# A change to a kernel

A Trainium2 kernel in raw Bass. Each change is traced through the code before it is run; then its result is given, and at the end why.

## The inputs

The reference program's inputs, by name, type and shape:

~~~text
L0_attn_x: float32 [1, 4096, 256]
L0_attn_rms_w: float32 [256]
L0_attn_W_in: float32 [256, 1024]
L0_attn_conv_w: float32 [512, 1, 4]
L0_attn_conv_b: float32 [512]
L0_attn_W_x: float32 [512, 544]
L0_attn_W_dt: float32 [512, 512]
L0_attn_A_log: float32 [512, 16]
L0_attn_W_out: float32 [512, 256]
L0_ffn_w1: float32 [8, 256, 704]
L0_ffn_w3: float32 [8, 256, 704]
L0_ffn_w2: float32 [8, 704, 256]
~~~

## The kernel

This version passes the check below. Parts that the changes do not touch are left out, as marked.

~~~python
import concourse.bass as bass
from concourse import mybir
from contextlib import ExitStack
f32 = mybir.dt.float32
bf16 = mybir.dt.bfloat16
ALU = mybir.AluOpType
ACT = mybir.ActivationFunctionType
def mamba_moe_layer(nc, x, rms_w, W_in, conv_w, conv_b, W_x, W_dt, A_log, W_out, w1, w3, w2, out):
    T, D = x.shape[1], x.shape[2]
    DI, N = A_log.shape
    TAPS = conv_w.shape[2]
    E, _, FF = w1.shape
    P = 128
    TC = T // E
    NT = TC // P
    KD = D // P
    ND = DI // P
    HALO = TAPS - 1
    NG = 2
    GPD = N // NG
    Q = ND * GPD
    NS = Q * NG
    RING = 4
# ... lines 24 to 26 left out
    SG = 4
    SQ = SG // NG
    DVE_BU = tuple(q for q in range(Q) if q % GPD in (0, 2, 4, 6, 7))
    POOL_BU = tuple(q for q in range(Q) if q not in DVE_BU)
# ... lines 31 to 36 left out
    with ctx:
# ... lines 38 to 41 left out
        def sem(name):
            return ctx.enter_context(nc.semaphore(name))
        b_all = sb("b_all", [P, N, TC])
        c_all = sb("c_all", [P, N, TC])
        ring = sb("ring", [P, RING, NG, TC])
        hc = sb("hc", [P, HC, NG, TC])
        dt_ = sb("dt_", [P, ND, TC])
        xs = sb("xs", [P, ND, TC])
# ... lines 50 to 69 left out
        cw = sb("cw", [P, ND, TAPS])
        cb = sb("cb", [P, ND])
# ... lines 72 to 89 left out
        wc_first = hb[:, 0:ND, :]
        wdt_ld = sres[:, :, :]
        ubank = pb("ubank")
# ... lines 93 to 96 left out
        PLAN = [
            (0, "front", "IN", 0, 1.2), (0, "front", "IN", 1, 1.4), (1, "front", "IN", 2, 2.2), (1, "front", "IN", 3, 2.4),
            (2, "front", "CV", 0, 4.2), (3, "front", "CV", 1, 5.2), (4, "back", "YT", 3, 5.4), (4, "front", "CV", 2, 6.2),
            (5, "front", "CV", 3, 7.2), (6, "back", "M", 0, 8.3), (7, "back", "M", 1, 9.3), (10, "front", "RES", 0, 11.2),
            (10, "front", "RES", 1, 11.4), (10, "front", "RES", 2, 12.2), (11, "front", "RES", 3, 12.4), (12, "scan", "YT", 0, 14.4),
            (12, "front", "BC", 0, 14.2), (13, "front", "DT", 0, 18.3), (14, "back", "OXT", 0, 15.4), (16, "back", "GATE", 0, 17.2),
            (16, "back", "GATE", 1, 17.4), (17, "back", "GATE", 2, 18.2), (17, "back", "GATE", 3, 18.4), (18, "back", "GATE", 4, 19.2),
            (18, "back", "TAIL", 0, 23.5), (19, "back", "UP", 0, 21.3), (20, "scan", "YT", 1, 21.5), (20, "back", "UP", 1, 22.2),
            (21, "back", "UP", 2, 22.4), (21, "back", "UP", 3, 23.2), (22, "back", "UP", 4, 23.4), (23, "front", "DT", 1, 25.3),
            (24, "front", "DT", 2, 28.2), (25, "back", "DOWN", 0, 28.4), (27, "front", "DT", 3, 32.4), (28, "back", "DOWN", 1, 31.3),
# ... lines 107 to 122 stand in the diff
        LAST = [
            (2, "back", "YT", 3, 3.1), (2, "back", "YT", 4, 3.2), (3, "back", "OXT", 0, 5.0), (5, "back", "GATE", 0, 6.0),
            (5, "back", "TAIL", 0, 6.6), (6, "back", "UP", 0, 7.0), (7, "back", "GATE", 1, 8.0), (8, "back", "UP", 1, 9.0),
            (9, "back", "GATE", 2, 10.0), (10, "back", "UP", 2, 11.0), (11, "back", "GATE", 3, 12.0), (12, "back", "UP", 3, 13.0),
            (13, "back", "GATE", 4, 14.0), (14, "back", "UP", 4, 15.0), (15, "back", "DN", 0, 16.0), (16, "back", "DN", 1, 17.0),
            (17, "back", "DN", 2, 18.0), (18, "back", "DN", 3, 19.0)]
        BANKS = {"XT": KD, "OXT": KD}
        PLACE, made = {}, [0] * NB
        out_at = [-100.0] * NB
        def here(part, i):
            if part in ("late", "late x"):
# ... lines 134 to 138 left out
            return {"scan": 0 <= i < E, "back": i >= 1, "front": 0 <= i < E - 1, "next": 0 <= i < E - 2}[part], i
# ... lines 140 to 149 left out
        full = [sem(f"full{b}") for b in range(NB)]
        free = [sem(f"free{b}") for b in range(NB)]
# ... lines 152 to 159 left out
        def wait_full(e, i, name, k):
            b, n = PLACE[i, name, k]
            e.wait_ge(full[b], n)
            return gbank[b]
        def wait_read(e, i, name, k):
            b, n = PLACE[i, name, k]
            e.wait_ge(free[b], n)
# ... lines 167 to 171 left out
        def wait_dt(e, c, d):
            wait_read(e, c - 1, "DT", d)
        def filled(ins, i, name, k):
            ins.then_inc(full[PLACE[i, name, k][0]], 1)
        def read_out(ins, i, name, k):
            ins.then_inc(free[PLACE[i, name, k][0]], 1)
        class Event:
            def __init__(self, name, number):
                self.sem, self.number = sem("s_" + name), number
            def wait(self, e, c, j=None):
                n = c * self.number + (self.number if j is None else j)
                if n > 0:
                    e.wait_ge(self.sem, n)
            def by(self, ins):
                ins.then_inc(self.sem, 1)
        x_in, x1_in, w13_in, w2_in, stored, win_in, wc_in, bc_out = (Event(n, k) for n, k in (
            ("x_in", 16), ("x1_in", 16), ("w13_in", 64), ("w2_in", 32), ("stored", 16), ("win_in", 16), ("wc_in", 16), ("bc_out", 16)))
        b_in = [Event(f"b_in{g}", 16) for g in range(N // SG)]
# ... lines 190 to 196 left out
        xs_ok = Event("xs_ok", ND)
        soft = Event("soft", 3 * ND)
        u_ok = Event("u_ok", ND)
        ub_ok = Event("ub_ok", ND)
        sr_ok = Event("sr_ok", 1)
        bud_ok = Event("bud_ok", len(DVE_BU))
        bup_ok = Event("bup_ok", len(POOL_BU))
# ... lines 204 to 208 left out
        yv_ok = Event("yv_ok", ND)
        x1a_ok = Event("x1a_ok", NT)
        bn2_ok = Event("bn2_ok", 1)
        stats2 = Event("stats2", 1)
        scales2 = Event("scales2", 4)
        xn2_ok = Event("xn2_ok", NT)
        silu_ok = Event("silu_ok", 3)
# ... lines 216 to 225 stand in the diff
        def wait_all_bu(e, c, q):
            bup_ok.wait(e, c, before(POOL_BU, q))
            bud_ok.wait(e, c, before(DVE_BU, q))
# ... lines 229 to 235 stand in the diff
        s_wk = sem("s_wk")
        s_wb = sem("s_wb")
        s_wx = sem("s_wx")
        s_tr = sem("s_tr")
        s_pr = sem("s_pr")
        s_wc = sem("s_wc")
        s_cv = sem("s_cv")
        s_hc, s_ln, s_nm = sem("s_hc"), sem("s_ln"), sem("s_nm")
# ... lines 244 to 248 left out
        spare = (ubank, ybank, *ebank)
        FED = 2
# ... lines 251 to 253 left out
        def run(table, table0, last, group, always=False):
# ... lines 255 to 265 left out
        def _(e):
            def load_x(c):
                e.dma_start(xin[:, :, :], rows(x, c)).then_inc(x_in.sem, 16)
            def load_x1(c):
                e.dma_start(summed(c)[:, :, :], rows(x, c)).then_inc(x1_in.sem, 16)
            def load_w13(c):
                for j, w in enumerate((w1, w3)):
                    src = w[bass.ds(c, 1), :, :].rearrange("a (k p) f -> p (a k) f", p=P)
                    e.dma_start(w13[:, :, j, :], src[:, :, 0:FT * P]).then_inc(w13_in.sem, 16)
                    e.dma_start(w13t[:, :, j * FR:(j + 1) * FR], src[:, :, FT * P:FF]).then_inc(w13_in.sem, 16)
            def load_w2(c):
                e.dma_start(w2s[:, 0:FT, :], w2[bass.ds(c, 1), 0:FT * P, :].rearrange("a (k p) d -> p (a k) d", p=P)).then_inc(w2_in.sem, 16)
                e.dma_start(w2s[P - FR:P, FT:FT + 1, :], w2[bass.ds(c, 1), FT * P:FF, :].rearrange("a p d -> p a d")).then_inc(w2_in.sem, 16)
            load_x(0)
            e.dma_start(wx_ld, W_x.rearrange("(k p) n -> p k n", p=P)).then_inc(s_wx_in, 16)
            e.dma_start(win[:, :, :], W_in.rearrange("(k p) n -> p k n", p=P)).then_inc(win_in.sem, 16)
            e.dma_start(wdt_ld, W_dt.rearrange("(k p) n -> p k n", p=P)).then_inc(s_wdt_in, 16)
            wait_full(e, -2, "XT", KD - 1)
            load_x(1)
            def load_b(c, g):
                wait_all_bu(e, c - 1, Q - GPD + SQ * (g + 1))
                bc_out.wait(e, c)
                e.dma_start(b_all[:, SG * g:SG * (g + 1), :], bc_kept[SG * g:SG * (g + 1), :].unsqueeze(0).broadcast_to([P, SG, TC])
                            ).then_inc(b_in[g].sem, 16)
            def load_c(c, g):
                ch_ok.wait(e, c - 1, Q - GPD + SQ * (g + 1))
                e.dma_start(c_all[:, SG * g:SG * (g + 1), :], bc_kept[N + SG * g:N + SG * (g + 1), :].unsqueeze(0).broadcast_to([P, SG, TC])
                            ).then_inc(c_in[g].sem, 16)
            wait_read(e, -1, "BC", 0)
            e.dma_start(bc_kept[:, :], bc_s).then_inc(bc_out.sem, 16)
            load_b(0, 1)
            load_c(0, 0)
            load_b(0, 2)
            load_c(0, 1)
            load_b(0, 3)
# ... lines 301 to 306 stand in the diff
                wait_read(e, -1, "WC", k)
            e.dma_start(wc_kept[:, :], wc_first.rearrange("p a b -> p (a b)")).then_inc(s_wk, 16)
            e.dma_start(wout[:, :, :], W_out.rearrange("(k p) n -> p k n", p=P)).then_inc(s_wout_in, 16)
            load_x1(0)
            load_w13(0)
            load_w2(0)
            def iteration(i):
                if 0 < i < E:
                    load_c(i, N // SG - 1)
                if has_front(i):
                    wait_full(e, i, "RES", ND - 1)
                    e.wait_ge(s_wk, 32)
                    e.dma_start(w_a[:, :], wc_kept[:, :]).then_inc(wc_in.sem, 16)
                if has_next(i):
                    wait_full(e, i - 1, "XT", KD - 1)
# ... lines 322 to 324 left out
                if has_front(i):
                    wait_read(e, i, "BC", 0)
                    for g in range(N // SG):
                        b_in[g].wait(e, i)
                        c_in[g].wait(e, i)
                    e.dma_start(bc_kept[:, :], bc_s).then_inc(bc_out.sem, 16)
# ... lines 331 to 340 left out
                if has_next(i):
                    wait_full(e, i, "DT", ND - 1)
                    e.dma_start(w_a[:, :], win_kept[:, :]).then_inc(win_in.sem, 16)
# ... lines 344 to 346 left out
                if has_back(i):
# ... lines 348 to 350 left out
                    e.dma_start(rows(out, i - 1), x1[:, :, :]).then_inc(stored.sem, 16)
# ... lines 352 to 359 left out
            for b in range(NT):
                wait_read(e, E, "DN", b)
                e.dma_start(rows(out, E - 1)[:, b:b + 1, :], summed(E - 1)[:, b:b + 1, :]).then_inc(stored.sem, 16)
            e.wait_ge(stored.sem, (E - 1) * 16 + NT * 16)
        @block.gpsimd
        def _(e):
            made = [0]
            def step(ins):
                made[0] += 1
                ins.then_inc(s_id, 1)
                e.wait_ge(s_id, made[0])
# ... lines 371 to 381 left out
            def hand_on(c, i):
# ... lines 383 to 402 left out
            def u_of(d):
                def job(c, i):
                    wait_dt(e, c, d)
                    xs_ok.wait(e, c)
                    ub_ok.wait(e, c - 1, d + 1)
                    u_ok.by(e.tensor_tensor(u[:, d, :], dt_[:, d, :], xs[:, d, :], ALU.mult))
                return job
            def bu(c, q):
                d, n = q // GPD, q % GPD * NG
                u_ok.wait(e, c, d + 1)
                if d == 0 or (c, d) == (0, 1):
                    b_in[n // SG].wait(e, c)
                if c == 0 and before(POOL_BU, q) == before(POOL_BU, FED):
                    bup_ok.wait(e, 0, before(POOL_BU, FED))
                cb, qb = tile_before(c, q, RING)
                ch_ok.wait(e, cb, qb + 1)
                st_ok.wait(e, cb, qb // 2 + 1)
                bup_ok.by(e.tensor_tensor(ring[:, q % RING, :, :], b_all[:, n:n + NG, :],
                                          u[:, d, :].unsqueeze(1).broadcast_to([P, NG, TC]), ALU.mult))
            def group(c, q):
                n = q % GPD * NG
                if (c, q) == (E - 1, Q - 1):
                    h_ok.wait(e, c, NG * q + 1)
# ... lines 426 to 428 left out
                h_ok.wait(e, c, NG * (q + 1))
# ... lines 430 to 432 left out
                ch_ok.by(e.tensor_tensor(hc[:, q % HC, :, :], ring[:, q % RING, :, :], c_all[:, n:n + NG, :], ALU.mult))
                r = q + AHEAD
                if r < Q and r in POOL_BU:
                    bu(c, r)
                elif r >= Q and r - Q in POOL_BU and has_scan(c + 1):
                    bu(c + 1, r - Q)
            def back(c, i):
                stats2.wait(e, c)
                xn2_ok.wait(e, c - 1)
                scales2.by(e.tensor_tensor(st2[:, 2, :], mv2[:, :, 0], minus, ALU.mult))
                scales2.by(e.tensor_scalar(st2[:, 0, :], mv2[:, :, 1], 1.0, EPS, ALU.mult, ALU.add))
                scales2.wait(e, c, 2)
                scales2.by(e.tensor_tensor(st2[:, 1, :], st2[:, 0, :], mhalf[:, 0, :], ALU.pow))
                scales2.wait(e, c, 3)
                scales2.by(e.tensor_tensor(st2[:, 3, :], st2[:, 2, :], st2[:, 1, :], ALU.mult))
# ... lines 448 to 460 stand in the diff
        def _(e):
            def scale_in():
                e.wait_ge(s_rwl, 16)
                win_in.wait(e, 0)
                for k in range(KD):
                    e.tensor_scalar(win[:, k, :], win[:, k, :], rw[:, k:k + 1], None, ALU.mult).then_inc(s_rw, 1)
            def taps():
                for d in range(ND):
                    for k in range(TAPS - 1):
                        e.tensor_scalar(cdiag[:, d, k, :], ident[:, :], cw[:, d, k:k + 1], None, ALU.mult).then_inc(s_cd, 1)
            def weights_x():
                e.wait_ge(s_wx_in, 16)
                e.tensor_copy(wbc[:, :, :], wx_ld[:, :, DI:DI + W]).then_inc(s_wb, 1)
                for j in range(ND):
                    e.wait_ge(s_tr, j + 1)
                    e.tensor_copy(wxT[:, j, :], spare[j][:, :]).then_inc(s_wx, 1)
            def weights_c():
                e.wait_ge(s_wb, 1)
# ... lines 479 to 505 stand in the diff
                for b in range(NT):
                    last = e.bn_stats(tmp[:, b, :], src[:, b, :])
                first.by(last)
                first.wait(e, c)
                take()
                for b in range(NT):
                    last = e.bn_aggr(dst[:, b, :], tmp[:, b, :])
# ... lines 513 to 518 left out
            def dt_of(d):
                def job(c, i):
                    soft.wait(e, c, 3 * (d + 1))
                    e_ok.wait(e, c - 1, GPD * NG * (d + 1))
                    u_ok.wait(e, c - 1, d + 1)
                    bank = wait_full(e, i, "DT", d)
                    read_out(e.scalar_tensor_tensor(dt_[:, d, :], bank[:, :], 0.0, xpre[:, d, HALO:HALO + TC], ALU.max, ALU.add), i, "DT", d)
                return job
            def convolved(d):
                def job(c, i):
                    u_ok.wait(e, c - 1, d + 1)
                    bank = wait_full(e, i, "CV", d)
                    read_out(e.scalar_tensor_tensor(xs[:, d, :], xpre[:, d, HALO:HALO + TC], cw[:, d, HALO:TAPS], bank[:, :], ALU.mult, ALU.add),
                             i, "CV", d)
                return job
            def bu(c, q):
                d, n = q // GPD, q % GPD * NG
                ub_ok.wait(e, c, d + 1)
                if d == 0 or (c, d) == (0, 1):
                    b_in[n // SG].wait(e, c)
                cb, qb = tile_before(c, q, RING)
                ch_ok.wait(e, cb, qb + 1)
                st_ok.wait(e, cb, qb // 2 + 1)
# ... lines 542 to 551 stand in the diff
                                                 op0=ALU.mult, op1=ALU.add))
                if q + 1 < Q and q + 1 in DVE_BU:
                    bu(c, q + 1)
                elif q + 1 == Q and has_scan(c + 1):
                    bu(c + 1, 0)
            def gated(d):
                def job(c, i):
                    bank = wait_full(e, i, "YT", d)
                    sr_ok.wait(e, c)
                    read_out(e.tensor_tensor(sres[:, d, :], bank[:, :], sres[:, d, :], ALU.mult), i, "YT", d)
                return job
            def add_rows(name, t, ready):
                def job(c, i):
                    bank = wait_full(e, i, name, t)
                    ready.wait(e, c)
                    two = summed(c)[:, 2 * t:2 * t + 2, :]
                    read_out(e.tensor_tensor(two, two, bank[:, :].rearrange("p (b d) -> p b d", b=2), ALU.add), i, name, t)
# ... lines 569 to 575 left out
            def last_c(c, i):
                q, n = Q - 1, N - 1
                h_ok.wait(e, c, NG * Q)
                c_in[n // SG].wait(e, c)
                y_ok.wait(e, c, q + 1 - HC)
                e.tensor_tensor(hc[:, q % HC, 1, :], ring[:, q % RING, 1, :], c_all[:, n, :], ALU.mult).then_inc(s_hc, 1)
            def gated_last(c, i):
                sr_ok.wait(e, c)
                for t in range(2):
                    bank, two = wait_full(e, i, "YT", ND - 1 + t), slice(2 * t * P, 2 * (t + 1) * P)
                    read_out(e.tensor_tensor(sres[:, ND - 1, two], bank[:, two], sres[:, ND - 1, two], ALU.mult), i, "YT", ND - 1 + t)
            def normal_last(c, i):
                e.wait_ge(s_ln, 2)
                e.scalar_tensor_tensor(st2[:, 3, :], mv2[:, :, 0], -1.0, st2[:, 1, :], ALU.mult, ALU.mult).then_inc(s_nm, 1)
# ... lines 590 to 597 left out
            def hidden_last(c, i):
# ... lines 599 to 601 left out
                for f in range(FT):
                    wait_read(e, i, "GATE", f)
                    bank = wait_full(e, i, "UP", f)
                    read_out(e.tensor_tensor(hb[:, f, :], hb[:, f, :], bank[:, :], ALU.mult), i, "UP", f)
            def add_last(c, i):
                for b in range(NT):
                    bank, row = wait_full(e, i, "DN", b), summed(c)[:, b, :]
                    read_out(e.tensor_tensor(row, row, bank[:, 0:D], ALU.add), i, "DN", b)
            def hidden(f):
                def job(c, i):
                    silu_ok.wait(e, c, 2)
                    bank = wait_full(e, i, "UP", f)
                    read_out(e.tensor_tensor(hb[:, f, :], hb[:, f, :], bank[:, :], ALU.mult), i, "UP", f)
                return job
            def hidden_tail(c, i):
                silu_ok.wait(e, c, 3)
                bank = wait_full(e, i, "TAIL", 0)
                read_out(e.tensor_tensor(hb[FR:P, FT, :], hb[FR:P, FT, :], bank[FR:P, :], ALU.mult), i, "TAIL", 0)
            e.wait_ge(s_id, POOL_CONSTS)
            x_stats(0, -2)
# ... lines 622 to 637 stand in the diff
                     (20, "scan", gated(1)), (20, "back", hidden(0)), (21, "back", hidden(1)), (21, "back", hidden(2)),
# ... lines 639 to 646 stand in the diff
                    (2, "back", add_rows("M", 1, x1a_ok)), (3, "back", x1_stats), (4, "back", normal_last),
                    (5, "back", turned_last), (6, "back", hidden_last), (7, "back", add_last)]
            run(table, table0, last, group)
        @block.scalar
        def _(e):
            LOG_EXP = "natural_log_exp_and_others"
            e.dma_start(rw[:, :], rms_w.rearrange("(d p) -> p d", p=P), allow_slow_non_contiguous=True).then_inc(s_rwl, 16)
            e.dma_start(cw[:, :, :], conv_w.rearrange("(d p) a k -> p d (a k)", p=P)).then_inc(s_small, 16)
            e.dma_start(cb[:, :], conv_b.rearrange("(d p) -> p d", p=P), allow_slow_non_contiguous=True).then_inc(s_small, 16)
            e.dma_start(a_neg[:, :, :], A_log.rearrange("(d p) n -> p d n", p=P)).then_inc(s_small, 16)
            e.preload_act_table_set(LOG_EXP)
            e.wait_ge(s_id, POOL_CONSTS)
            def group(c, q):
                d = q // GPD
                wait_dt(e, c, d)
                for n in range(NG):
                    j = q * NG + n
                    h_ok.wait(e, c, j - 1)
                    k = q % GPD * NG + n
                    e_ok.by(e.activation(ebank[j % 2][:, :], dt_[:, d, :], ACT.Exp, scale=a_neg[:, d, k:k + 1]))
                if q % 2 == 0 and (q > 0 or c > 0):
                    cs, qs = tile_before(c, q, 2)
                    h_ok.wait(e, cs, NG * (qs + 2))
# ... lines 670 to 674 left out
            def u_bank(c, d):
                u_ok.wait(e, c, d + 1)
                bud_ok.wait(e, c, before(DVE_BU, d * GPD))
                ub_ok.by(e.activation(ubank[:, :], u[:, d, :], ACT.Copy))
            def move(name, k, i, dst, bias=None):
                bank = wait_full(e, i, name, k)
                if bias is None:
                    ins = e.activation(dst, bank[:, :], ACT.Copy)
                else:
                    ins = e.activation(dst, bank[:, :], ACT.Identity, bias=bias)
                read_out(ins, i, name, k)
            def normal(c, i):
                scales.wait(e, c)
                for b in range(NT):
                    xn_ok.by(e.activation(xin[:, b, :], xin[:, b, :], ACT.Identity,
                                          bias=st[:, 5, b:b + 1], scale=st[:, 2, b:b + 1]))
            def turned(name):
                def job(c, i):
                    for k in range(KD):
                        move(name, k, i, xT[:, k, :])
                return job
            def before_conv(*ds):
                def job(c, i):
                    for d in ds:
                        if c > 0:
                            wait_dt(e, c - 1, d)
                        move("IN", d, i, xpre[:, d, HALO:HALO + TC])
                return job
            def res(*ds):
                def job(c, i):
                    sr_ok.wait(e, c - 1)
                    for d in ds:
                        move("RES", d, i, sres_n[:, d, :])
                return job
            def silus(_, i):
                c = i + 1
                if has_front(i):
                    wait_read(e, i, "CV", ND - 1)
# ... lines 713 to 718 left out
                wait_read(e, i - 1, "RES", ND - 1)
# ... lines 720 to 723 left out
            def bc_read(c, i):
                bc_out.wait(e, c - 1)
                bank = wait_full(e, i, "BC", 0)
                read_out(e.activation(bc_s, bank[0:W, :], ACT.Copy), i, "BC", 0)
            def y_read(d):
                def job(c, i):
                    y_ok.wait(e, c, GPD * (d + 1))
                    if d > 0:
                        wait_full(e, c, "YT", d - 1)
                    elif c > 0:
                        wait_full(e, c, "YT", ND - 1)
                    yv_ok.by(e.activation(yt[:, :], ybank[:, :], ACT.Copy))
                return job
            def softplus(d):
                def job(c, i):
                    raw, part = wait_full(e, i, "DT", d), xpre[:, d, HALO:HALO + TC]
                    soft.by(e.activation(part, raw[:, :], ACT.Abs))
                    soft.wait(e, c, 3 * d + 1)
                    soft.by(e.activation(part, part, ACT.Exp, scale=-1.0))
                    soft.wait(e, c, 3 * d + 2)
                    soft.by(e.activation(part, part, ACT.Ln, bias=1.0))
                return job
            def first_u(c, i):
                u_bank(0, 0)
            def wc_rest(*ks):
                def job(c, i):
                    for k in ks:
                        bank = wait_full(e, i, "WC", k)
                        read_out(e.activation(wc_first[:, k, P:DI], bank[:, 0:DI - P], ACT.Copy), i, "WC", k)
                return job
            def residual(c, i):
                x1_in.wait(e, c)
                kept_ok.wait(e, c + 1, 1)
                for b in range(NT):
                    x1a_ok.by(e.activation(summed(c)[:, b, :], summed(c)[:, b, :], ACT.Identity,
                                           bias=kept[:, 1, 0, b:b + 1], scale=kept[:, 1, 1, b:b + 1]))
            def y_last(c, i):
                y_ok.wait(e, c, Q)
                wait_full(e, c, "YT", ND - 2)
# ... lines 763 to 765 left out
            def scales_last(c, i):
                stats2.wait(e, c)
                e.activation(st2[:, 0, :], mv2[:, :, 1], ACT.Ln, bias=consts[:, 5, 0:1]).then_inc(s_ln, 1)
                e.wait_ge(s_ln, 1)
                e.activation(st2[:, 1, :], st2[:, 0, :], ACT.Exp, scale=-0.5).then_inc(s_ln, 1)
# ... lines 771 to 780 left out
            def normal2(c, i):
                scales2.wait(e, c)
                for b in range(NT):
                    xn2_ok.by(e.activation(xn2[:, b, :], x1[:, b, :], ACT.Identity,
                                           bias=st2[:, 3, b:b + 1], scale=st2[:, 1, b:b + 1]))
            def gate(*fs):
                def job(c, i):
                    for f in fs:
                        move("GATE", f, i, hb[:, f, :])
                return job
            def tails(c, i):
                bank = wait_full(e, i, "TAIL", 0)
                silu_ok.by(e.activation(hb[FR:P, FT, :], bank[0:FR, :], ACT.Copy))
            def gate_silus(c, i):
                e.preload_act_table(ACT.Silu)
                wait_read(e, i, "GATE", FT - 1)
                silu_ok.by(e.activation(hb[:, 0:FT, :], hb[:, 0:FT, :], ACT.Silu))
                silu_ok.wait(e, c, 1)
                silu_ok.by(e.activation(hb[FR:P, FT, :], hb[FR:P, FT, :], ACT.Silu))
                e.preload_act_table_set(LOG_EXP)
            normal(0, -2)
            turned("XT")(0, -2)
            e.wait_ge(s_small, 48)
            e.activation(a_neg[:, :, :], a_neg[:, :, :], ACT.Exp).then_inc(s_an, 1)
            e.wait_ge(s_an, 1)
# ... lines 806 to 819 stand in the diff
                     (16, "front", softplus(0)), (17, "back", gate(0, 1)), (18, "back", gate(2, 3)), (19, "scan", y_read(1)),
                     (19, "back", gate(4)), (19, "back", tails), (20, "back", gate_silus), (23, "front", softplus(1)),
                     (26, "front", softplus(2)), (27, "scan", y_read(2)), (28, "next", normal), (30, "front", softplus(ND - 1)),
# ... lines 823 to 832 stand in the diff
            run(table, table0, last, group)
        @block.tensor
        def _(e):
            def product(out_ap, terms):
                for n, (a, b) in enumerate(terms):
                    last = e.matmul(out_ap, a, b, start=(n == 0), stop=(n == len(terms) - 1))
                return last
            def cols(n):
                return slice(n * P, (n + 1) * P)
            def weights_x():
                e.wait_ge(s_id, POOL_CONSTS)
# ... lines 844 to 848 left out
            def weights_c():
                e.wait_ge(s_wdt_in, 16)
                e.wait_ge(s_wx, ND)
                for k in range(ND):
                    last = product(ubank[:, cols(k)], [(wxT[:, j, cols(k)], wdt_ld[:, j, 0:P]) for j in range(ND)])
                last.then_inc(s_pr, 1)
# ... lines 855 to 857 left out
            def spread(n):
                if n == 0:
                    wait_read(e, -1, "BC", 0)
                bank = wait_free(e, -1, "SEL", n)
# ... lines 862 to 878 left out
            def y_turn(d):
                def job(c, i):
                    yv_ok.wait(e, c, d + 1)
                    bank = wait_free(e, i, "YT", d)
                    for b in range(NT):
                        last = e.transpose(bank[:, cols(b)], yt[:, cols(b)], ident[:, :])
                    filled(last, i, "YT", d)
                return job
            def y_last(c, i):
                for t in range(2):
                    yv_ok.wait(e, c, ND + t)
                    bank = wait_free(e, i, "YT", ND - 1 + t)
# ... lines 891 to 893 left out
            def project_ahead(t):
                def job(c, i):
                    e.wait_ge(s_wout_in, 16)
                    for k in range(ND - 1):
                        wait_read(e, c, "YT", k)
                    bank = wait_free(e, i, "M", t)
                    for b in range(2):
                        for k in range(ND - 1):
                            e.matmul(bank[:, b * D:(b + 1) * D], sres[:, k, cols(2 * t + b)], wout[:, k, :],
                                     start=(b == 0 and k == 0), stop=False, skip_group_check=True)
                return job
            def project_last(c, i):
                for t in range(2):
                    wait_read(e, i, "YT", ND - 1 + t)
# ... lines 908 to 920 left out
                def job(c, i):
                    bank, tok = wait_free(e, i, "DN", b), cols(b)
                    if b == 0:
                        w2_in.wait(e, c)
                        for f in range(FT - 1):
                            wait_read(e, i, "UP", f)
                        wait_read(e, i, "TAIL", 0)
                    for f in range(FT - 1):
                        e.matmul(bank[:, 0:D], hb[:, f, tok], w2s[:, f, :], start=(f == 0), stop=False)
                    e.matmul(bank[:, 0:D], hb[FR:P, FT, tok], w2s[FR:P, FT, :], start=False, stop=False)
                    if b == 0:
                        wait_read(e, i, "UP", FT - 1)
                    filled(e.matmul(bank[:, 0:D], hb[:, FT - 1, tok], w2s[:, FT - 1, :], start=False, stop=True), i, "DN", b)
                return job
            def turn(name, src, done):
                def job(c, i):
                    done.wait(e, c)
                    for k in range(KD):
                        bank = wait_free(e, i, name, k)
                        for b in range(NT):
                            last = e.transpose(bank[:, cols(b)], src[:, b, cols(k)], ident[:, :])
                        filled(last, i, name, k)
                return job
            def project_in(name, d):
                def job(c, i):
                    if (name, d) == ("IN", 0):
                        if c == 0:
                            e.wait_ge(s_rw, KD)
                        elif c > 1:
                            win_in.wait(e, c - 1)
                        for k in range(KD):
                            wait_read(e, i - 1, "XT", k)
                    m = d + (ND if name == "RES" else 0)
                    bank = wait_free(e, i, name, d)
                    filled(product(bank[:, :], [(win[:, k, cols(m)], xT[:, k, :]) for k in range(KD)]), i, name, d)
                return job
            def convolve(d):
                def job(c, i):
                    wait_read(e, i, "IN", d)
                    if c == 1 and d == 0:
                        e.wait_ge(s_cd, ND * (TAPS - 1))
                    bank = wait_free(e, i, "CV", d)
                    filled(product(bank[:, :], [(cdiag[:, d, k, :], xpre[:, d, k:k + TC]) for k in range(TAPS - 1)]), i, "CV", d)
                return job
            def bc(c, i):
                if c == 0:
                    e.wait_ge(s_wb, 1)
                xs_ok.wait(e, c)
                bank = wait_free(e, i, "BC", 0)
                filled(product(bank[0:W, :], [(wbc[:, k, :], xs[:, k, :]) for k in range(ND)]), i, "BC", 0)
            def dt_in(d):
# ... lines 972 to 977 stand in the diff
                    else:
                        wc_in.wait(e, c - 1)
                    w = wc if c > 0 else wc_first
                    bank = wait_free(e, i, "DT", d)
                    filled(product(bank[:, :], [(w[:, k, cols(d)], xs[:, k, :]) for k in range(ND)]), i, "DT", d)
                return job
            def project(t):
                def job(c, i):
                    e.wait_ge(s_wout_in, 16)
                    wait_read(e, i, "YT", ND - 1)
                    bank = wait_free(e, i, "M", t)
                    for b in range(2):
                        last = product(bank[:, b * D:(b + 1) * D], [(sres[:, k, cols(2 * t + b)], wout[:, k, :]) for k in range(ND)])
                    filled(last, i, "M", t)
                return job
            def expand(name, f):
                def job(c, i):
                    if (name, f) == ("GATE", 0):
                        w13_in.wait(e, c)
                        for k in range(KD):
                            wait_read(e, i, "OXT", k)
                    bank = wait_free(e, i, name, f)
                    filled(product(bank[:, :], [(w13[:, k, int(name == "UP"), cols(f)], xT[:, k, :]) for k in range(KD)]), i, name, f)
# ... lines 1001 to 1005 left out
                def job(c, i):
                    w2_in.wait(e, c)
                    wait_read(e, i, "TAIL", 0)
                    if t == 0:
                        wait_read(e, i, "UP", FT - 1)
                    bank = wait_free(e, i, "DOWN", t)
                    half(bank, 2 * t)
# ... lines 1013 to 1018 left out
                def job(c, i):
                    filled(half(gbank[PLACE[i, "DOWN", t][0]], 2 * t + 1), i, "DOWN", t)
                return job
            jobs = {"XT": lambda k: turn("XT", xin, xn_ok), "OXT": lambda k: turn("OXT", xn2, xn2_ok), "YT": y_turn,
                    "IN": lambda d: project_in("IN", d), "RES": lambda d: project_in("RES", d), "M": project, "CV": convolve,
                    "GATE": lambda f: expand("GATE", f), "UP": lambda f: expand("UP", f), "TAIL": lambda k: tail,
                    "BC": lambda k: bc, "DT": dt_in, "DOWN": contract}
            weights_x()
            jobs["XT"](0)(0, -2)
# ... lines 1028 to 1035 stand in the diff
                weights_rest(k)
            table = [(at, part, jobs[name](k)) for at, part, name, k, _ in PLAN if part != "ahead"]
            table += [(31, "ahead", project_ahead(0)), (31, "ahead", project_ahead(1))]
            last = [(2, "back", y_last), (2, "back", project_last), (3, "back", turn_last)]
            last += [(at, "back", jobs[name](k)) for at, _, name, k, _ in LAST if name in ("GATE", "UP", "TAIL")]
            last += [(at, "back", contract_last(b)) for at, _, name, b, _ in LAST if name == "DN"]
            table += [(26, "back", contract_on(0)), (29, "back", contract_on(1))]
            table0 = [(at, part, jobs[name](k)) for at, part, name, k, _ in FIRST]
            run(table, table0, last, group, always=True)
# ... lines 1045 to 1062 left out
~~~

## The check

Each version is built for the chip and then run in the instruction-level simulator with its race detector on. The run must end, and the outputs must be finite and agree with the reference within bounds. A version can fail by a data race, a semaphore race, a deadlock, NaN or inf, wrong values, a read of memory that it has not written, or a refusal by the build. The simulator fills memory that was never written with NaN and refuses most reads of bytes that still belong to an earlier tile.

## Change 1, to the kernel above

~~~diff
--- before.py
+++ after.py
@@ -107,16 +107,16 @@
             (29, "scan", "YT", 2, 31.4), (30, "next", "XT", 0, 31.6)]
         SETUP = [
             (0, "next", "XT", 0, 1.5), (1, "front", "IN", 0, 2.5), (2, "front", "IN", 1, 3.5), (3, "front", "IN", 2, 4.5),
-            (4, "front", "IN", 3, 5.5), (5, "front", "BC", 0, 6.0), (6, "front", "DT", 0, 6.5), (6, "front", "SEL", 0, 7.0),
+            (4, "front", "IN", 3, 5.5), (5, "front", "DT", 0, 6.5), (6, "front", "BC", 0, 6.0), (6, "front", "SEL", 0, 7.0),
             (6, "front", "SEL", 1, 7.2), (7, "front", "SEL", 2, 7.4), (7, "front", "SEL", 3, 7.6), (8, "front", "WC", 0, 8.2),
             (8, "front", "WC", 1, 8.4), (9, "front", "WC", 2, 8.6), (9, "front", "WC", 3, 8.8)]
         FIRST = [
-            (0, "late", "DT", 1, 4.2), (1, "late", "DT", 2, 5.2), (2, "late", "DT", 3, 7.2), (3, "late", "RES", 0, 6.2),
-            (4, "late", "RES", 1, 6.4), (5, "late", "RES", 2, 7.3), (5, "late", "RES", 3, 7.4), (6, "late x", "XT", 0, 8.4),
-            (8, "front", "IN", 0, 9.2), (8, "front", "IN", 1, 9.4), (9, "front", "IN", 2, 10.2), (9, "front", "IN", 3, 10.4),
-            (10, "front", "CV", 0, 11.2), (11, "front", "CV", 1, 12.2), (12, "scan", "YT", 0, 14.4), (12, "front", "CV", 2, 13.2),
-            (13, "front", "CV", 3, 14.2), (16, "front", "RES", 0, 17.2), (16, "front", "RES", 1, 17.4), (17, "front", "RES", 2, 18.2),
-            (17, "front", "RES", 3, 18.4), (18, "front", "BC", 0, 20.2), (20, "front", "DT", 0, 23.2), (20, "scan", "YT", 1, 22.5),
+            (0, "late", "DT", 1, 4.2), (3, "late", "DT", 2, 7.2), (4, "late", "DT", 3, 8.2), (5, "late", "RES", 0, 8.3),
+            (5, "late", "RES", 1, 8.4), (6, "late", "RES", 2, 9.1), (6, "late", "RES", 3, 9.2), (7, "late x", "XT", 0, 9.4),
+            (9, "front", "IN", 0, 10.2), (9, "front", "IN", 1, 10.4), (10, "front", "IN", 2, 11.2), (10, "front", "IN", 3, 11.4),
+            (11, "front", "CV", 0, 12.2), (12, "front", "CV", 1, 13.2), (12, "scan", "YT", 0, 15.4), (13, "front", "CV", 2, 14.2),
+            (14, "front", "CV", 3, 15.2), (16, "front", "RES", 0, 18.2), (16, "front", "RES", 1, 18.4), (17, "front", "RES", 2, 19.2),
+            (17, "front", "RES", 3, 19.4), (19, "front", "BC", 0, 20.2), (20, "front", "DT", 0, 23.2), (20, "scan", "YT", 1, 22.5),
             (23, "front", "DT", 1, 25.3), (24, "front", "DT", 2, 28.2), (27, "front", "DT", 3, 32.4), (29, "scan", "YT", 2, 31.4),
             (30, "next", "XT", 0, 31.6)]
         PLAN += [(31, "ahead", "M", 0, 36.1), (31, "ahead", "M", 1, 36.2)]
@@ -216,10 +216,7 @@
         def before(tiles, q):
             return sum(t < q for t in tiles)
         def wait_bu(e, c, q):
-            if c == 0 and q < FED:
-                for n in range(NG):
-                    wait_read(e, -1, "SEL", q * NG + n)
-            elif q in POOL_BU:
+            if q in POOL_BU:
                 bup_ok.wait(e, c, before(POOL_BU, q) + 1)
             else:
                 bud_ok.wait(e, c, before(DVE_BU, q) + 1)
@@ -229,7 +226,7 @@
         def tile_before(c, q, by):
             return (c, q - by) if q >= by else (c - 1, q - by + Q)
         s_small, s_wx_in, s_wdt_in, s_wout_in = sem("s_small"), sem("s_wx_in"), sem("s_wdt_in"), sem("s_wout_in")
-        s_id, s_rwl = sem("s_id"), sem("s_rwl")
+        s_id, s_rwl, s_tap = sem("s_id"), sem("s_rwl"), sem("s_tap")
         s_rw = sem("s_rw")
         s_cd = sem("s_cd")
         s_an = sem("s_an")
@@ -301,6 +298,7 @@
             load_c(0, 2)
             load_b(0, 0)
             load_c(0, 3)
+            b_in[0].wait(e, 0)
             e.wait_ge(s_rw, KD)
             e.dma_start(win_kept[:, :], w_a[:, :]).then_inc(s_wk, 16)
             for k in range(ND):
@@ -448,13 +446,12 @@
             front(0, -2)
             hand_on(0, -1)
             front(1, -1)
-            u_of(0)(0, -1)
             for q in range(FED, AHEAD):
                 if q in POOL_BU:
                     bu(0, q)
             table = [(0, "scan", u_of(ND - 1)), (9, "back", back), (18, "front", u_of(0)), (21, "handed", hand_on),
                      (22, "next", front), (25, "front", u_of(1)), (28, "front", u_of(2))]
-            table0 = [(5, "late", u_of(1)), (6, "late", u_of(2)), (8, "late", u_of(3)), (21, "handed", hand_on),
+            table0 = [(5, "late", u_of(1)), (8, "late", u_of(2)), (9, "late", u_of(3)), (21, "handed", hand_on),
                       (22, "next", front), (24, "front", u_of(0)), (25, "front", u_of(1)), (28, "front", u_of(2))]
             run(table, table0, [], group)
         @block.vector
@@ -479,27 +476,29 @@
                 e.wait_ge(s_pr, 1)
                 e.tensor_copy(wc_first[:, :, 0:P], ubank[:, :].rearrange("p (k n) -> p k n", k=ND)).then_inc(s_wc, 1)
             def convolve_first(d):
+                e.wait_ge(s_tap, d + 1)
                 bank = wait_full(e, -1, "IN", d)
-                e.tensor_scalar(xs[:, d, :], bank[:, :], cw[:, d, HALO:TAPS], None, ALU.mult).then_inc(s_cv, 1)
                 for back in range(1, TAPS):
-                    e.wait_ge(s_cv, (TAPS - 1) * d + back)
                     k = HALO - back
                     last = e.scalar_tensor_tensor(xs[:, d, back:TC], bank[:, 0:TC - back], cw[:, d, k:k + 1], xs[:, d, back:TC],
                                                   ALU.mult, ALU.add)
                     if k > 0:
                         last.then_inc(s_cv, 1)
+                        e.wait_ge(s_cv, (TAPS - 2) * d + back)
                 read_out(e.tensor_copy(xpre[:, d, 0:HALO], bank[:, TC - HALO:TC]), -1, "IN", d)
-            def feed(q):
+            def first_u():
+                wait_dt(e, 0, 0)
+                u_ok.by(e.tensor_tensor(u[:, 0, :], dt_[:, 0, :], xs[:, 0, :], ALU.mult))
+            def feed(q, n):
                 u_ok.wait(e, 0, 1)
+                bank = wait_full(e, -1, "SEL", q * NG + n)
+                read_out(e.tensor_tensor(ring[:, q, n, :], bank[:, :], u[:, 0, :], ALU.mult), -1, "SEL", q * NG + n)
+            def fed(c, i):
                 for n in range(NG):
-                    bank = wait_full(e, -1, "SEL", q * NG + n)
-                    read_out(e.tensor_tensor(ring[:, q, n, :], bank[:, :], u[:, 0, :], ALU.mult), -1, "SEL", q * NG + n)
-            def fed(q):
-                def job(c, i):
-                    feed(q)
-                    bud_ok.wait(e, 0, 1)
-                    bup_ok.by(take())
-                return job
+                    feed(1, n)
+                bud_ok.by(take())
+                bud_ok.wait(e, 0, 1)
+                bup_ok.by(take())
             def take():
                 return e.tensor_copy(taken[:, :], ident[0:1, 0:1])
             def row_stats(c, src, tmp, dst, first, second):
@@ -542,10 +541,15 @@
                 bud_ok.by(e.tensor_tensor(ring[:, q % RING, :, :], b_all[:, n:n + NG, :],
                                           ubank[:, :].unsqueeze(1).broadcast_to([P, NG, TC]), ALU.mult))
             def group(c, q):
-                wait_bu(e, c, q)
+                if c > 0 or q >= FED:
+                    wait_bu(e, c, q)
                 st_ok.wait(e, c - 1, q // 2 + 1)
                 for n in range(NG):
                     j = q * NG + n
+                    if c == 0 and q == 0:
+                        feed(q, n)
+                    if c == 0 and q < FED:
+                        wait_read(e, -1, "SEL", j)
                     e_ok.wait(e, c, j + 1)
                     row = ring[:, q % RING, n, :]
                     h_ok.by(e.tensor_tensor_scan(row, ebank[j % 2][:, :], row, initial=state[:, q, n:n + 1],
@@ -622,16 +626,12 @@
             weights_x()
             scale_in()
             e.wait_ge(s_small, 48)
-            convolve_first(0)
-            convolve_first(1)
-            weights_c()
-            convolve_first(2)
-            convolve_first(3)
+            for d in range(ND):
+                convolve_first(d)
             x_stats(1, -1)
             taps()
             dt_of(0)(0, -1)
-            feed(0)
-            bud_ok.by(take())
+            first_u()
             table = [(3, "front", convolved(0)), (4, "back", gated(ND - 1)), (4, "front", convolved(1)), (5, "front", convolved(2)),
                      (6, "front", convolved(3)), (7, "back", add_rows("M", 0, x1a_ok)), (8, "back", add_rows("M", 1, x1a_ok)),
                      (8, "back", x1_stats), (13, "scan", gated(0)), (17, "front", dt_of(0)), (20, "next", x_stats),
@@ -639,8 +639,8 @@
                      (22, "back", hidden(3)), (22, "back", hidden(4)), (22, "back", hidden_tail), (24, "front", dt_of(1)),
                      (27, "front", dt_of(2)), (27, "back", add_rows("DOWN", 0, xn2_ok)), (30, "back", add_rows("DOWN", 1, xn2_ok)),
                      (30, "scan", gated(2)), (31, "front", dt_of(ND - 1))]
-            table0 = [(0, "late", fed(1)), (4, "late", dt_of(1)), (5, "late", dt_of(2)), (7, "late", dt_of(3)), (11, "front", convolved(0)),
-                      (12, "front", convolved(1)), (13, "front", convolved(2)), (14, "front", convolved(3)), (14, "scan", gated(0)),
+            table0 = [(0, "late", fed), (4, "late", dt_of(1)), (7, "late", dt_of(2)), (8, "late", dt_of(3)), (12, "front", convolved(0)),
+                      (13, "front", convolved(1)), (14, "front", convolved(2)), (15, "front", convolved(3)), (15, "scan", gated(0)),
                       (20, "next", x_stats), (21, "scan", gated(1)), (23, "front", dt_of(0)), (24, "front", dt_of(1)),
                       (27, "front", dt_of(2)), (30, "scan", gated(2)), (31, "front", dt_of(ND - 1))]
             last = [(0, "back", last_c), (1, "back", gated_last), (2, "back", add_rows("M", 0, x1a_ok)),
@@ -806,14 +806,27 @@
             e.activation(a_neg[:, :, :], a_neg[:, :, :], ACT.Copy, scale=-1.0).then_inc(s_an, 1)
             e.wait_ge(s_an, 2)
             e.preload_act_table(ACT.Silu)
-            for d in range(ND):
+            def tap(d):
+                bank = wait_full(e, -1, "IN", d)
+                e.activation(xs[:, d, :], bank[:, :], ACT.Copy, scale=cw[:, d, HALO:TAPS]).then_inc(s_tap, 1)
+            def silu_first(d):
                 wait_read(e, -1, "IN", d)
-                ins = e.activation(xs[:, d, :], xs[:, d, :], ACT.Silu, bias=cb[:, d:d + 1])
-                xs_ok.by(ins)
+                xs_ok.by(e.activation(xs[:, d, :], xs[:, d, :], ACT.Silu, bias=cb[:, d:d + 1]))
+            tap(0)
+            tap(1)
+            tap(2)
+            silu_first(0)
+            tap(3)
+            silu_first(1)
+            silu_first(2)
+            e.wait_ge(s_wb, 1)
+            e.wait_ge(s_pr, 1)
+            e.activation(wc_first[:, :, 0:P], ubank[:, :].rearrange("p (k n) -> p k n", k=ND), ACT.Copy).then_inc(s_wc, 1)
+            silu_first(3)
             e.preload_act_table_set(LOG_EXP)
+            softplus(0)(0, -1)
             bc_read(0, -1)
             normal(1, -1)
-            softplus(0)(0, -1)
             table = [(1, "front", before_conv(0, 1)), (2, "front", before_conv(2, 3)), (3, "back", y_read(ND - 1)),
                      (5, "back", residual), (8, "scan", silus), (10, "scan", y_read(0)), (11, "front", res(0, 1)),
                      (12, "front", res(2, 3)), (12, "back", normal2), (14, "front", bc_read), (15, "back", turned("OXT")),
@@ -823,10 +836,10 @@
                      (31, "next", turned("XT"))]
             table += [(27, "ahead", residual)]
             last = [(0, "back", y_last), (1, "back", scales_last), (2, "back", turned_last), (3, "back", silus_last)]
-            table0 = [(0, "scan", first_u), (0, "late", wc_rest(0, 1)), (1, "late", wc_rest(2, 3)), (3, "late", softplus(1)),
-                      (4, "late", softplus(2)), (6, "late", softplus(3)), (6, "late", res(0, 1)), (7, "late", res(2, 3)),
-                      (8, "late x", turned("XT")), (9, "front", before_conv(0, 1)), (10, "front", before_conv(2, 3)),
-                      (10, "scan", y_read(0)), (15, "scan", silus), (17, "front", res(0, 1)), (18, "front", res(2, 3)),
+            table0 = [(0, "scan", first_u), (2, "late", wc_rest(0, 1)), (2, "late", wc_rest(2, 3)), (3, "late", softplus(1)),
+                      (6, "late", softplus(2)), (7, "late", softplus(3)), (8, "late", res(0, 1)), (8, "late", res(2, 3)),
+                      (9, "late x", turned("XT")), (10, "front", before_conv(0, 1)), (11, "front", before_conv(2, 3)),
+                      (11, "scan", y_read(0)), (15, "scan", silus), (18, "front", res(0, 1)), (19, "front", res(2, 3)),
                       (19, "scan", y_read(1)), (20, "front", bc_read), (22, "front", softplus(0)), (23, "front", softplus(1)),
                       (26, "front", softplus(2)), (27, "scan", y_read(2)), (28, "next", normal),
                       (30, "front", softplus(ND - 1)), (31, "next", turned("XT"))]
@@ -972,6 +985,7 @@
                 def job(c, i):
                     if c == 0:
                         e.wait_ge(s_wc, 1)
+                        xs_ok.wait(e, c)
                         if d > 0:
                             for k in range(ND):
                                 wait_read(e, -1, "WC", k)
@@ -1028,8 +1042,8 @@
             for d in range(ND):
                 jobs["IN"](d)(0, -1)
             weights_c()
+            jobs["DT"](0)(0, -1)
             jobs["BC"](0)(0, -1)
-            jobs["DT"](0)(0, -1)
             for n in range(FED * NG):
                 spread(n)
             for k in range(ND):
~~~

### Trace

1. The diff, in order.
   - SETUP puts DT 0 ahead of BC 0. FIRST moves late DT, RES and XT and front IN, CV and BC by up to four slots, which changes PLACE on the gbanks.
   - `wait_bu` loses its SEL branch. A semaphore `s_tap` is added.
   - Sync waits for `b_in[0]` before the `win_kept` store.
   - gpsimd drops `u_of(0)(0, -1)`; its late u_of jobs stand at 5, 8, 9.
   - Vector: `convolve_first` loses its first product, `first_u` is new, `feed` takes n, `fed` does tile 1 and both takes, and `group` feeds tile 0. `weights_c` is no longer called and table0 moves.
   - Scalar: `tap`, `silu_first`, the `wc_first` copy, softplus(0) before bc_read, and table0.
   - Tensor: DT 0 before BC 0, with `xs_ok.wait(e, c)` in dt_in.

2. Tap and convolve. Does vector read xs[:, d] before scalar wrote it? `tap` waits for IN d full, writes all of xs[:, d, :] and increments `s_tap`. Vector opens with `e.wait_ge(s_tap, d + 1)`; the taps are issued 0, 1, 2, 3, so count d+1 means tap d. The same wait keeps ACT and DVE off one PSUM bank at once, since vector touches IN d's bank only after tap d.

3. The s_cv counts, from `s_cv, (TAPS - 2) * d + back`. The code uses k = 2, 1, 0, so TAPS is 4 if HALO is 3. For d=0: back=1 increments to 1 and waits 1, back=2 increments to 2 and waits 2, back=3 has k=0 and does neither. For d=3 the waits are 7 and 8, with 6 earlier increments. Each in-place RMW is separated. After it, `read_out(e.tensor_copy(xpre...` gives IN d's read, on which `silu_first` waits; the DVE queue is FIFO, and the passing version handed xs to silu by this same increment.

4. Operand legality. The new form is `ACT.Copy, scale=cw[:, d, HALO:TAPS]`, a [P,1] pointer scale. The Trainium skill's ScalarE page gives ACTIVATE scale and bias as immediates or per-partition pointers whatever the table, and puts copy in every set as filler. cw is loaded before: scalar has passed `s_small, 48`. Whether the builder restricts Copy's scale is not printed; the kernel uses Identity only where the bias is a pointer.

5. Old bytes under xs. wx_ld's definition is left out; could scalar now write xs over a live wx_ld? IN 0 waits `s_rw, KD`, which vector's scale_in raises after weights_x, so the wbc copy and the transposes precede any tap.

6. wc_first on scalar. It waits `s_wb` and `s_pr`, the two waits vector's weights_c had, then increments `s_wc` once. PE computes weights_c after IN 3 and does not need silu_first(3), so scalar's block before silu_first(3) ends. ubank is later rewritten by scalar's own u_bank, behind `u_ok.wait(e, c, d + 1)`; u_ok comes from first_u, itself after DT 0, which waits s_wc.

7. DT 0 before BC 0. PE waits `s_wc` 1 and xs_ok 4. Scalar issues silu_first(3), then softplus(0), which waits DT 0 full, then bc_read. PE fills DT 0, then BC, in the same order. Vector's x_stats(1) precedes dt_of(0), and normal(1) needs gpsimd's front(1), which stands before any bu. No cycle.

8. first_u has no xs_ok wait. Is xs[:, 0] ordered? Vector's dt_of(0) waited `soft` 3 and DT 0 full; PE waited xs_ok 4 before DT 0. `wait_dt(e, 0, 0)` covers dt_. So both inputs are complete.
   u_ok now comes from two engines: vector's 1, then gpsimd's u_of(1). That job waits for DT 1's read, made by vector after `feed` had waited `u_ok.wait(e, 0, 1)`. The increments are ordered.

9. Tile 0 and tile 1. Group (0,0): feed(0,0), wait SEL 0 read, e_ok 1, scan, then feed(0,1), wait SEL 1 read, e_ok 2, scan. `fed` fills tile 1; group (0,1) waits SEL 2 and 3. The removed wait_bu branch is thus replaced.
   `fed` raises bud_ok to 1, waits for it, then raises bup_ok to 1; that wait also separates the two writes of `taken`. bu(0,2) makes bud_ok 2, as wait_bu(0,2) expects (before = 1, plus 1). gpsimd's first bu, q=3, waits bup_ok 1, so that semaphore's increments are ordered too. Group (0,0) needs nothing from bu(0,3).

10. Banks, taking four gbanks and the earliest release (the allocator is left out). DT 0 and BC follow IN 0 and IN 1, SEL 0 and 1 follow IN 2 and 3, SEL 2 takes BC's, SEL 3 DT 0's, and WC 0 to 3 take the SEL banks. The SEL reads are in vector's group 0 and fed, before WC is needed.
    PE's DT 1 at slot 0 waits for WC reads that scalar makes at 2. Scalar groups 1 and 2 need h_ok up to 4, vector's tiles 0 and 1, and nothing from PE. DT 1 is then read at 4, after softplus(1) at 3.

11. Middle slots. DT 2 and DT 3 fill at PE 3 and 4; softplus at 6 and 7; dt_of at 7 and 8. RES 3 at PE 6 takes DT 3's bank, so PE stands until vector 8. Vector 8 needs bu(0,8), which needs ch_ok of tile 4 and ub_ok 2. u_of(1) at gpsimd 5 follows dt_of(1) at 4. Scalar res(2, 3) at 8 waits for this PE fill, after its own group 8 exps, so vector group 8 finishes.
    XT at PE 7 uses RES 0 and 1's banks, read at scalar 8; IN at 9 waits for XT reads at scalar 9; CV 0 at 11 follows before_conv at 10.

12. Slot 15 is tight: scalar's silus waits CV 3's read, which vector's convolved(3) now makes at 15, after group 15 and its trailing bu(0,16). That bu waits ub_ok 3. If u_bank(0,2) came only in scalar's group 16, this would lock. The call in scalar's group is left out. However, a separate `first_u` for (0,0) shows the ordinary call sits in the preceding tile's group; one at q % GPD == 0 would already serve tile 0. In group 15 it waits bud_ok 10, met by bu(0,15) at vector group 14's end. gated(0) at 15 follows convolved(3), then waits sr_ok, apparently from silus; no circle appears.

13. Later slots. RES 0 to 3 at PE 16 and 17 take CV and YT banks read by vector 15. BC at 19 and DT 0 at 20 take RES banks read at scalar 18; YT 1 takes RES 2's, read at 19. u_of(2) and u_of(3) at gpsimd 8 and 9 follow dt_of at 7 and 8. convolved at vector 12 onward waits u_ok of tile 0's chunk, met by gpsimd 9.
    Sync's `b_in[0].wait(e, 0)` follows its own load_b(0, 0) and only delays the store.

14. Weighing. No fault is certain. What remains is the unseen position of u_bank at slot 15 (a possible deadlock) and the builder's view of a pointer scale on Copy. The riskiest new access is vector's in-place update of xs written by scalar, closed by `e.wait_ge(s_tap, d + 1)`. The forecast is a pass.

Verdict before the run: it passes the check (chance of passing: 82 in 100).

### Result

The version passed the check.

## Why change 1 passed

A near version failed with a data race:

~~~text
RaceCondition: Single-core race (core 0)
READ(xs) without proper synchronization with prior op WRITE(xs) which is DVE instruction #29, but this READ is only synchronized with DVE instructions through #28.
Prior Instruction I-2088 : DVE TensorScalarPtr wait:S[full1]>=2 out=[dt.float32@xs_set+1537:[[2048, 128], [1, 511]]] in=[dt.float32@gbank1_set:[[512, 128], [1, 511]], dt.float32@cw_set+14:[[16, 128], [1, 1]], dt.float32@xs_set+1537:[[2048, 128], [1, 511]]] op0=AluOpType.mult reverse0=False op1=AluOpType.add reverse1=False apply_transpose=False is_tensor_scalar_addr=False is_scalar_tensor_tensor=True is_tensor_tensor_scan=False negate_second_output=False  update:S[s_cv]++1
[cut]
~~~

From that version to this one:

~~~diff
--- before.py
+++ after.py
@@ -488,4 +488,5 @@
                 read_out(e.tensor_copy(xpre[:, d, 0:HALO], bank[:, TC - HALO:TC]), -1, "IN", d)
             def first_u():
+                wait_dt(e, 0, 0)
                 u_ok.by(e.tensor_tensor(u[:, 0, :], dt_[:, 0, :], xs[:, 0, :], ALU.mult))
             def feed(q, n):
@@ -985,4 +986,5 @@
                     if c == 0:
                         e.wait_ge(s_wc, 1)
+                        xs_ok.wait(e, c)
                         if d > 0:
                             for k in range(ND):
~~~

The easiest place to break was PE's first DT product, which reads all of xs: `(w[:, k, cols(d)], xs[:, k, :]) for k in range(ND)`. The change issues `jobs["DT"](0)(0, -1)` before `jobs["BC"](0)(0, -1)`, so BC's `xs_ok.wait(e, c)` no longer stands in front of it. What remains, besides the wait for its own bank, is `e.wait_ge(s_wc, 1)`. Scalar now raises s_wc after `silu_first(2)` and before `silu_first(3)`, so it orders PE only behind vector's read of IN 2.

The line that keeps it right is the added `xs_ok.wait(e, c)`: it waits for ND = 4 silus, and the last follows vector's read of IN 3.

The near version lacks that line, and also `wait_dt(e, 0, 0)` in `first_u`, which orders vector's read of dt_ behind its own `dt_of(0)`. Its message names the write at `xs_set+1537`, 511 elements: 3·512 + 1, so d = 3, back = 1. The reader is cut off, but of the two added lines only the one in `dt_in` stands before a read of xs[:, 3], since `first_u` reads only `xs[:, 0, :]`; so the reader is a DT product on PE, and DT 0 is the first. "Through #28" fits a reader that knows vector up to the end of `convolve_first(2)`, with #29 the first product of `convolve_first(3)`.

In the starting kernel BC was issued first, and its xs_ok wait protected DT 0 on the same queue. The rule comes from the message and the code: a cross-engine read needs a wait that reaches the last writer. The Trainium skill agrees that engines synchronize only through semaphores.

The trace in hindsight. The forecast was right. Steps 7 and 8 decided it: "PE waits `s_wc` 1 and xs_ok 4" and "PE waited xs_ok 4 before DT 0". They used that wait for a cycle check and for xs[:, 0]; neither asked what s_wc alone would leave open for xs[:, 3], the read most at risk. Step 14 named the s_tap handover as riskiest instead.

One count is false: step 1 says that FIRST moves jobs "by up to four slots", but the largest move is two (DT 2 from 1 to 3, DT 3 from 2 to 4, RES 0 from 3 to 5). No later step rests on it.

Step 10 assumed four gbanks with the allocator left out, and steps 11 and 13 build on it. Step 12 guessed where u_bank is called. The pass settles the deadlock doubt of step 12 and the builder's view of a pointer scale on Copy, for this build and simulator only; a chip was not run.

To carry over. When a change swaps two jobs on one queue or moves a semaphore's increment to another engine, list every slice the job now in front reads and check that its own waits, or those in front of it on the same queue, reach the last writer of each slice, here above all xs[:, 3].
